# A change to a kernel

A Trainium2 kernel in raw Bass. Each change is traced through the code before it is run; then its result is given, and at the end why.

## The inputs

From the reference program:

~~~python
kernel_name = 'mk_xattn_ffn_d2_seqx_r4_2d5f15'
~~~

The reference program's inputs, by name, type and shape:

~~~text
x: float32 [8, 112, 1024]
ctx_4096: float32 [8, 375, 1024]
mask_BxSxS2_ff0: float32 [8, 112, 375]
L0_xattn_Wq: float32 [1024, 1024]
L0_xattn_bq: float32 [1024]
L0_xattn_Wk: float32 [1024, 1024]
L0_xattn_bk: float32 [1024]
L0_ffn_A: float32 [4, 16, 1024]
L0_ffn_B: float32 [4, 1024, 16]
L0_ffn_Wr: float32 [4, 1024]
L1_xattn_wq: float32 [1024, 4096]
L1_xattn_wk: float32 [1024, 1024]
L1_xattn_wv: float32 [1024, 1024]
L1_xattn_wo: float32 [4096, 1024]
L1_ffn_route_w: float32 [8, 1024]
L1_ffn_A: float32 [8, 16, 1024]
L1_ffn_Bw: float32 [8, 1024, 16]
~~~

## The kernel

This version passes the check below. Parts that the changes do not touch are left out, as marked.

~~~python
from contextlib import ExitStack
import concourse.bass as bass
from concourse import mybir
F32 = mybir.dt.float32
F32R = mybir.dt.float32r
ALU = mybir.AluOpType
ACT = mybir.ActivationFunctionType
AX = mybir.AxisListType.X
P = 128
BATCH, SEQ, DIM = 8, 112, 1024
KEYS = 375
KEYS_EVEN = 376
KEY_TILES, KEY_TILE = 3, 125
CH = DIM // P
TOK = BATCH * SEQ
HALF = TOK // 2
QUAD = HALF // SEQ
# ... lines 18 to 28 left out
def f32(ap):
    return ap.bitcast(F32)
def take_waits(eng, passed):
    eng.sem_inc(passed, 1)
class NormSems:
    def __init__(self, sem, name):
        self.moments = sem(f"{name}_moments")
        self.rstd = sem(f"{name}_rstd")
        self.normed = sem(f"{name}_normed")
        self.turned = sem(f"{name}_turned")
        self.evacuated = sem(f"{name}_evac")
class NormBuffers:
    def __init__(self, sb, name, slots):
# ... lines 42 to 45 left out
        self.xn = sb(f"{name}_xn", [SEQ, slots, DIM])
def norm_moments(dve, s, buf, n, k, x, passed):
    for h in range(2):
        dve.bn_stats(buf.stats[:, k, h, :], x[:, h * 512:(h + 1) * 512]).then_inc(s.moments, 1)
    dve.wait_ge(s.moments, 4 * n + 2)
    take_waits(dve, passed)
    dve.bn_aggr(buf.mv[:, k, :], buf.stats[:, k]).then_inc(s.moments, 1)
    dve.wait_ge(s.moments, 4 * n + 3)
    dve.tensor_scalar(buf.ve[:, k:k + 1], buf.mv[:, k, 1:2], EPS, None, ALU.add).then_inc(s.moments, 1)
def norm_rstd(pool, s, buf, n, k, minus_half):
    pool.wait_ge(s.moments, 4 * n + 4)
    pool.tensor_tensor(buf.rstd[:, k:k + 1], buf.ve[:, k:k + 1], minus_half, ALU.pow).then_inc(s.rstd, 1)
def norm_apply(dve, s, buf, n, k, x):
    dve.wait_ge(s.rstd, n + 1)
    dve.tensor_scalar(buf.xn[:, k, :], x, buf.mv[:, k, 0:1], buf.rstd[:, k:k + 1],
                      ALU.subtract, ALU.mult).then_inc(s.normed, 1)
def norm_turn(pe, s, buf, n, k, banks, ident):
    pe.wait_ge(s.normed, n + 1)
    for j in range(2):
        for c in range(4):
            ch = 4 * j + c
            last = pe.transpose(banks[j][:, c * SEQ:(c + 1) * SEQ], buf.xn[:, k, ch * P:(ch + 1) * P],
                                ident[0:SEQ, 0:SEQ])
        last.then_inc(s.turned, 1)
class LoraSems:
    def __init__(self, sem, name):
# ... lines 72 to 75 left out
        self.turned = sem(f"{name}_mturned")
# ... lines 77 to 95 left out
def lora_gates(dve, s, buf, n, mid, tri, top, softmax):
# ... lines 97 to 103 left out
    other = buf.lg[:, :].unsqueeze(1).broadcast_to(over)
    own = buf.lg[:, :].unsqueeze(2).broadcast_to(over)
# ... lines 106 to 109 left out
    dve.tensor_tensor(buf.eq[:, :, :], buf.eq[:, :, :], tri, ALU.mult).then_inc(s.chain, 1)
    dve.wait_ge(s.chain, base + 4)
    dve.tensor_tensor(buf.gt[:, :, :], buf.gt[:, :, :], buf.eq[:, :, :], ALU.add).then_inc(s.chain, 1)
    dve.wait_ge(s.chain, base + 5)
    dve.tensor_reduce(buf.rank[:, :], buf.gt[:, :, :], AX, ALU.add).then_inc(s.chain, 1)
    dve.wait_ge(s.chain, base + 6)
    if softmax:
# ... lines 117 to 120 left out
        dve.tensor_tensor(buf.exs[:, :], buf.ex[:, :], buf.sel[:, :], ALU.mult).then_inc(s.chain, 1)
        dve.wait_ge(s.chain, base + 9)
        dve.tensor_reduce(buf.tot[:, :], buf.exs[:, :], AX, ALU.add).then_inc(s.chain, 1)
# ... lines 124 to 126 left out
        dve.tensor_scalar(buf.gate[:, :], buf.exs[:, :], buf.inv[:, 0:1], L0_SCALE,
                          ALU.mult, ALU.mult).then_inc(s.gated, 1)
    else:
        dve.tensor_scalar(buf.sel[:, :], buf.rank[:, :], float(top), None, ALU.is_lt).then_inc(s.chain, 1)
        dve.wait_ge(s.chain, base + 7)
        dve.tensor_tensor(buf.gate[:, :], buf.lg[:, :], buf.sel[:, :], ALU.mult).then_inc(s.gated, 1)
    dve.wait_ge(s.gated, 2 * n + 1)
    dve.tensor_tensor(buf.mw[:, :].rearrange("t (e r) -> t e r", e=e),
                      mid[:, 0:first].rearrange("t (e r) -> t e r", e=e),
                      buf.gate[:, :].unsqueeze(2).broadcast_to([SEQ, e, RANK]), ALU.mult).then_inc(s.gated, 1)
# ... lines 137 to 139 left out
        last = pe.matmul(mid[:, 0:width], xnt[:, c, :], aw[:, c, :], start=(c == 0), stop=(c == CH - 1))
    last.then_inc(s.mid, 1)
def lora_turn(pe, s, buf, n, bank, ident, passed):
    pe.wait_ge(s.gated, 2 * n + 2)
    take_waits(pe, passed)
    pe.transpose(bank[0:buf.e * RANK, 0:SEQ], buf.mw[:, :], ident[0:SEQ, 0:SEQ]).then_inc(s.turned, 1)
def lora_up(pe, s, buf, n, banks, bw):
    pe.wait_ge(s.staged, n + 1)
    for h in range(2):
        pe.matmul(banks[h], buf.mwt[:, :], bw[:, h * 512:(h + 1) * 512],
                  start=True, stop=True).then_inc(s.up, 1)
def split_product(pe, out, stationary, moving, first, last):
    for i, (a, b) in enumerate(PASSES):
        mm = pe.matmul(out, stationary[a], moving[b], start=(first and i == 0),
                       stop=(last and i == 2))
    return mm
def build(nc, x, ctx_nat, ctx_t, mask, wq0_t, wk0, bq, bk, a0, b0, wq1, wk1, wv1, wo1, a1, b1,
          rope_q, rope_k, ident_in, tri0_in, tri1_in, out):
    kt_dram = nc.dram_tensor("k_rotated", (BATCH, GROUPS, P, KEYS_EVEN), F32, kind="Internal").ap()
    v_dram = nc.dram_tensor("v_rows", (BATCH, KEY_TILES, KEY_TILE, DIM), F32, kind="Internal").ap()
    q_dram = nc.dram_tensor("q_rotated", (HEADS, P, TOK), F32, kind="Internal").ap()
    x2_dram = nc.dram_tensor("x_after_layer0", (BATCH, SEQ, DIM), F32, kind="Internal").ap()
    with ExitStack() as outer:
        def sb(name, shape, dt=F32, ctx=outer):
            return ctx.enter_context(nc.sbuf_tensor(name, shape, dt))
        def sem(name, ctx=outer):
            return ctx.enter_context(nc.semaphore(name))
        banks = [outer.enter_context(nc.psum_tensor(f"bank{i}", [P, 512], F32)) for i in range(8)]
        k = Shared()
        k.x, k.ctx_nat, k.ctx_t, k.mask, k.ident_in, k.out = x, ctx_nat, ctx_t, mask, ident_in, out
        k.wq0_t, k.wk0, k.bq, k.bk = wq0_t, wk0, bq, bk
        k.wq1, k.wk1, k.wv1, k.wo1 = wq1, wk1, wv1, wo1
        k.a0, k.b0, k.a1, k.b1, k.tri0, k.tri1 = a0, b0, a1, b1, tri0_in, tri1_in
        k.rope_q, k.rope_k = rope_q, rope_k
        k.kt_dram, k.v_dram, k.q_dram, k.x2_dram = kt_dram, v_dram, q_dram, x2_dram
        k.banks, k.passed = banks, sem("passed")
        k.ident, k.minus_half = sb("ident", [P, P]), sb("minus_half", [SEQ, 1])
        with ExitStack() as layer0:
            k.qp = sb("qp_then_xn3", [P, CH, TOK], ctx=layer0)
            k.qb = sb("q_dot_bk", [1, TOK], ctx=layer0)
            query_phase(nc, k)
            key_phase(nc, k)
            layer0_phase(nc, k)
            query1_phase(nc, k)
        with ExitStack() as layer1:
            k.yt = sb("y_t", [P, CH, TOK], ctx=layer1)
            attention_phase(nc, k)
def buffers_of(nc, ctx):
    def sb(name, shape, dt=F32):
        return ctx.enter_context(nc.sbuf_tensor(name, shape, dt))
    def pair(name, shape):
        return [ctx.enter_context(nc.sbuf_tensor(f"{name}_{p}", shape, F32R)) for p in ("high", "low")]
    def sem(name):
        return ctx.enter_context(nc.semaphore(name))
    return sb, pair, sem
def query_phase(nc, k):
# ... lines 196 to 241 stand in the diff
            with sp.Fori(0, CH // 2) as i:
                for slot in range(2):
# ... lines 244 to 277 stand in the diff
                               scale=1.0 / 32.0).then_inc(qb_done, 1)
        @block.gpsimd
        def _(pool):
# ... lines 281 to 330 stand in the diff
                        dve.wait_ge(acc, 4 * i + 2 * t + h + 5 + 2 * CH)
                        dve.tensor_scalar(k.qp[:, bass.ds(2 * i + t, 1), h * HALF:(h + 1) * HALF],
                                          bank[2 * t + h][:, 0:HALF].unsqueeze(1), 1.0 / 32.0, None,
                                          ALU.mult).then_inc(q_done, 1)
        @block.tensor
# ... lines 336 to 369 stand in the diff
        bank = k.banks
        w = pair("wk1", [P, GROUPS, CH, P])
        w_raw = sb("wk1_raw", [P, 2, CH, P])
        ct = pair("k_ctx_t", [P, 2, CH, KEYS_EVEN])
        c_raw = sb("k_ctx_raw", [P, 2, 2, KEYS_EVEN])
        rope = sb("k_rope", [P, 2, KEYS_EVEN])
        straight, crossed = sb("k_straight", [P, 2, KEYS_EVEN]), sb("k_crossed", [P, 2, KEYS_EVEN])
        rotated = sb("k_rotated_sb", [P, 4, KEYS_EVEN])
        consts = sem("k_consts")
        w_in = [sem(f"k_w_in{i}") for i in range(2)]
        w_high = sem("k_w_high")
        w_low = sem("k_w_low")
        c_in = [sem(f"k_c_in{i}") for i in range(2)]
        c_high = sem("k_c_high")
        c_low = sem("k_c_low")
        acc = sem("k_acc")
        read = sem("k_read")
        ready = sem("k_ready")
        stored = [sem(f"k_stored{i}") for i in range(4)]
        block = ctx.enter_context(nc.Block())
        pairs = CH // 2
        def in_order(eng, start, batch):
            batch(0, 0)
            start()
            with eng.Fori(0, BATCH // 2 - 1) as i:
                batch(2 * i + 1, 1)
                batch(2 * i + 2, 0)
            batch(BATCH - 1, 1)
        @block.sync
        def _(sp):
            def load_ctx(b, slot):
                for j in range(pairs):
                    sp.wait_ge(c_low, pairs * b + j + 1)
                    sp.dma_start(c_raw[:, j % 2], k.ctx_t[b, :, 2 * j:2 * j + 2, :]).then_inc(c_in[j % 2], 16)
            def store(b):
                for g in range(GROUPS):
                    sp.wait_ge(ready, GROUPS * b + g + 3)
                    sp.dma_start(k.kt_dram[b, g], rotated[:, g % 4]).then_inc(stored[g % 4], 16)
            load_ctx(0, 0)
            sp.dma_start(rope[:, :, :], k.rope_k).then_inc(consts, 16)
            with sp.Fori(0, GROUPS // 2) as i:
                for t in range(2):
                    sp.wait_ge(w_low, 2 * i + t + 1)
                    sp.dma_start(w_raw[:, t], k.wk1[2 * i + t]).then_inc(w_in[t], 16)
            with sp.Fori(0, BATCH // 2 - 1) as i:
                load_ctx(2 * i + 1, 1)
                store(2 * i)
                load_ctx(2 * i + 2, 0)
                store(2 * i + 1)
            load_ctx(BATCH - 1, 1)
            store(BATCH - 2)
            store(BATCH - 1)
            for s in stored:
                sp.wait_ge(s, 16 + 16 * BATCH * GROUPS // 4)
        @block.scalar
        def _(act):
            def ctx_high(b, slot):
                act.wait_ge(acc, GROUPS * b + GROUPS)
                for j in range(pairs):
                    act.wait_ge(c_in[j % 2], 16 * (2 * b + j // 2) + 16)
                    act.activation(ct[0][:, slot, 2 * j:2 * j + 2, :], c_raw[:, j % 2],
                                   ACT.Copy).then_inc(c_high, 1)
            def weights_high():
                with act.Fori(0, GROUPS // 2) as i:
                    for t in range(2):
                        act.wait_ge(w_in[t], 16 * i + 16)
                        take_waits(act, k.passed)
                        act.activation(w[0][:, bass.ds(2 * i + t, 1)], w_raw[:, t:t + 1],
                                       ACT.Copy).then_inc(w_high, 1)
            in_order(act, weights_high, ctx_high)
        @block.gpsimd
        def _(pool):
            pool.sem_inc(w_low, 2)
            pool.sem_inc(c_low, 2)
            def ctx_low(b, slot):
                for j in range(pairs):
                    pool.wait_ge(c_high, pairs * b + j + 1)
                    at = ct[0][:, slot, 2 * j:2 * j + 2, :]
                    pool.tensor_tensor(ct[1][:, slot, 2 * j:2 * j + 2, :], c_raw[:, j % 2], f32(at),
                                       ALU.subtract).then_inc(c_low, 1)
            def weights_low():
                with pool.Fori(0, GROUPS // 2) as i:
                    for t in range(2):
                        pool.wait_ge(w_high, 2 * i + t + 1)
                        pool.tensor_tensor(w[1][:, bass.ds(2 * i + t, 1)], w_raw[:, t:t + 1],
                                           f32(w[0][:, bass.ds(2 * i + t, 1)]), ALU.subtract).then_inc(w_low, 1)
            in_order(pool, weights_low, ctx_low)
        @block.vector
        def _(dve):
            dve.sem_inc(read, 8)
            dve.sem_inc(ready, 2)
            for s in stored:
                dve.sem_inc(s, 16)
            dve.wait_ge(consts, 16)
            with dve.Fori(0, BATCH // 2) as i:
                for t in range(2):
                    for g in range(GROUPS):
                        n = GROUPS * (2 * i + t) + g
                        dve.wait_ge(acc, n + 17)
                        dve.wait_ge(ready, n + 1)
                        rotate(dve, bank[g][:, 0:KEYS_EVEN], rope[:, 0, :], rope[:, 1, :],
# ... lines 471 to 473 left out
                        dve.tensor_tensor(rotated[:, g % 4], straight[:, g % 2], crossed[:, g % 2],
                                          ALU.add).then_inc(ready, 1)
        @block.tensor
        def _(pe):
            pe.sem_inc(acc, 16)
            with pe.Fori(0, BATCH // 2) as i:
                for t in range(2):
                    b = 2 * i + t
                    for g in range(GROUPS):
                        pe.wait_ge(read, GROUPS * b + g + 1)
                        pe.wait_ge(w_low, g + 3)
                        for c in range(CH):
                            if g == 0 and c % 2 == 0:
                                pe.wait_ge(c_low, pairs * b + c // 2 + 3)
                            mm = split_product(pe, bank[g][:, 0:KEYS_EVEN], [p[:, g, c, :] for p in w],
                                               [p[:, t, c, :] for p in ct], c == 0, c == CH - 1)
                        mm.then_inc(acc, 1)
def rotate(dve, product, cos, sin, straight, crossed):
    half = P // 2
    dve.tensor_tensor(straight, product, cos, ALU.mult)
    dve.tensor_tensor(crossed[0:half], product[half:P], sin[half:P], ALU.mult)
    return dve.tensor_tensor(crossed[half:P], product[0:half], sin[0:half], ALU.mult)
def layer0_phase(nc, k):
    with ExitStack() as ctx:
        sb, pair, sem = buffers_of(nc, ctx)
        bank = k.banks
        score_bank, turn_bank, v_bank, row_banks, xn_banks = bank[0], bank[1], bank[2:4], bank[4:6], bank[6:8]
        width = L0_EXPERTS * RANK + L0_EXPERTS
        wv = pair("wv1", [P, CH, DIM])
        ct = pair("c_ctx_t", [P, 2, CH, KEYS_EVEN])
        c_raw = sb("c_ctx_raw", [P, 2, 2, KEYS_EVEN])
        cn = sb("ctx_rows", [P, KEY_TILES, DIM])
        xr = sb("c_x_rows", [SEQ, 2, DIM])
        qp = pair("q_prime", [P, CH, SEQ])
        qb = sb("qb_row", [1, SEQ])
        ones = sb("ones_row", [1, KEYS_EVEN])
# ... lines 510 to 516 left out
        aw, bw = sb("a0_sb", [P, CH, width]), sb("b0_sb", [L0_EXPERTS * RANK, DIM])
        tri = sb("tri0_sb", [SEQ, L0_EXPERTS, L0_EXPERTS])
        consts, ones_set = sem("c_consts"), sem("c_ones_set")
        w_in = [sem(f"c_w_in{i}") for i in range(2)]
        w_high, w_low = sem("c_w_high"), sem("c_w_low")
        c_in = [sem(f"c_c_in{i}") for i in range(2)]
        c_high, c_low = sem("c_c_high"), sem("c_c_low")
        cn_in, x_in = sem("c_cn_in"), [sem(f"c_x_in{i}") for i in range(2)]
        x_out = [sem(f"c_x_out{i}") for i in range(2)]
        q_high, q_low = sem("c_q_high"), sem("c_q_low")
# ... lines 527 to 535 left out
        def batches(eng, batch):
            with eng.Fori(0, BATCH // 2 - 1) as i:
                batch(i, 0, True)
                batch(i, 1, True)
            batch(BATCH // 2 - 1, 0, True)
            batch(BATCH // 2 - 1, 1, False)
        @block.sync
        def _(sp):
# ... lines 544 to 547 left out
            def load_rows(i, t):
                sp.wait_ge(x_out[t], 16 * i + 16)
                sp.dma_start(xr[:, t], k.x[2 * i + t]).then_inc(x_in[t], 16)
# ... lines 551 to 557 left out
            for c in range(CH):
                sp.wait_ge(w_low, c + 1)
                sp.dma_start(cn[:, c % 2, :], k.wv1[:, c, :]).then_inc(w_in[c % 2], 16)
            load_rows(0, 0)
            sp.wait_ge(w_low, CH + 2)
# ... lines 563 to 583 left out
            for t in range(2):
                sp.wait_ge(v_stored[t], 16 + 16 * 3 * BATCH)
                sp.wait_ge(x_out[t], 16 + 16 * BATCH // 2)
        @block.scalar
        def _(act):
            for s in v_stored:
                act.sem_inc(s, 16)
            act.sem_inc(v_read, 2)
            def ctx_high(b, slot, js):
                for j in js:
                    act.wait_ge(c_in[j % 2], 16 * (2 * b + j // 2) + 16)
                    act.activation(ct[0][:, slot, 2 * j:2 * j + 2, :], c_raw[:, j % 2],
                                   ACT.Copy).then_inc(c_high, 1)
            def query_high(b):
                act.activation(qp[0][:, :, :], k.qp[:, :, bass.ds(SEQ * b, SEQ)], ACT.Copy).then_inc(q_high, 1)
                act.activation(qb[:, :], k.qb[:, bass.ds(SEQ * b, SEQ)], ACT.Copy).then_inc(q_high, 1)
            query_high(0)
            ctx_high(0, 0, range(pairs))
            for c in range(CH):
                act.wait_ge(w_in[c % 2], 16 * (c // 2) + 16)
                act.activation(wv[0][:, c, :], cn[:, c % 2, :], ACT.Copy).then_inc(w_high, 1)
            def batch(i, t, ahead):
                b = 2 * i + t
                def read_v(p):
                    act.wait_ge(v_acc, 6 * b + p + 1)
                    act.wait_ge(v_stored[p % 2], 16 * (3 * b + p // 2) + 16)
                    act.activation(v_out[:, p % 2], v_bank[p % 2][0:KEY_TILE, :], ACT.Copy).then_inc(v_read, 1)
                act.wait_ge(maxed, b + 1)
                act.activation(e[:, 0:KEYS], score_bank[0:SEQ, 0:KEYS], ACT.Exp, bias=nmax[:, :],
                               accum_out=total[:, :]).then_inc(exped, 1)
                if ahead:
                    query_high(b + 1)
# ... lines 616 to 619 left out
                act.activation(et[:, :, :], turn_bank[0:KEY_TILE, 0:KEY_TILES * SEQ].rearrange(
                    "p (c t) -> p c t", c=KEY_TILES), ACT.Copy).then_inc(e_staged, 1)
# ... lines 622 to 625 left out
                for j in range(2):
                    act.wait_ge(s2.turned, 2 * b + j + 1)
                    act.activation(xnt[:, 4 * j:4 * j + 4, :],
                                   xn_banks[j][:, 0:HALF].rearrange("p (c t) -> p c t", c=4),
                                   ACT.Copy).then_inc(s2.evacuated, 1)
                read_v(3)
                act.wait_ge(sl.chain, 11 * b + 8)
                act.activation(lora.ex[:, :], lora.lg[:, :], ACT.Exp, bias=lora.nmax[:, :]).then_inc(sl.gate_exp, 1)
                read_v(4)
                act.wait_ge(sl.turned, b + 1)
                act.activation(lora.mwt[:, :], turn_bank[0:L0_EXPERTS * RANK, 0:SEQ],
                               ACT.Copy).then_inc(sl.staged, 1)
                read_v(5)
                for j in range(2):
                    act.wait_ge(s3.turned, 2 * b + j + 1)
                    take_waits(act, k.passed)
                    act.activation(k.qp[:, 4 * j:4 * j + 4, bass.ds(SEQ * b, SEQ)],
                                   xn_banks[j][:, 0:HALF].rearrange("p (c t) -> p c t", c=4),
                                   ACT.Copy).then_inc(s3.evacuated, 1)
            batches(act, batch)
        @block.gpsimd
        def _(pool):
            pool.sem_inc(w_low, 2)
            pool.sem_inc(c_low, 2)
            def ctx_low(b, slot):
                for j in range(pairs):
                    pool.wait_ge(c_high, pairs * b + j + 1)
                    pool.tensor_tensor(ct[1][:, slot, 2 * j:2 * j + 2, :], c_raw[:, j % 2],
                                       f32(ct[0][:, slot, 2 * j:2 * j + 2, :]), ALU.subtract).then_inc(c_low, 1)
            def query_low(b):
                pool.wait_ge(q_high, 2 * b + 1)
                pool.tensor_tensor(qp[1][:, :, :], k.qp[:, :, bass.ds(SEQ * b, SEQ)], f32(qp[0][:, :, :]),
                                   ALU.subtract).then_inc(q_low, 1)
            query_low(0)
            ctx_low(0, 0)
            for c in range(CH):
                pool.wait_ge(w_high, c + 1)
                pool.tensor_tensor(wv[1][:, c, :], cn[:, c % 2, :], f32(wv[0][:, c, :]),
                                   ALU.subtract).then_inc(w_low, 1)
            def batch(i, t, ahead):
                b = 2 * i + t
                if ahead:
                    query_low(b + 1)
                    ctx_low(b + 1, 1 - t)
                norm_rstd(pool, s2, ln2, b, 0, k.minus_half[:, :])
                norm_rstd(pool, s3, ln3, b, 0, k.minus_half[:, :])
            batches(pool, batch)
        @block.vector
        def _(dve):
            for s in x_out:
                dve.sem_inc(s, 16)
            dve.memset(ones[:, :], 1.0).then_inc(ones_set, 1)
            dve.wait_ge(consts, 48)
            def batch(i, t, ahead):
# ... lines 680 to 686 left out
                dve.wait_ge(x_in[t], 16 * i + 16)
                for h in range(2):
                    dve.wait_ge(attended, 2 * b + h + 1)
                    cols = slice(h * 512, (h + 1) * 512)
                    dve.scalar_tensor_tensor(out=xr[:, t, cols], in0=row_banks[h][0:SEQ, :], scalar=inv[:, 0:1],
                                             in1=xr[:, t, cols], op0=ALU.mult,
                                             op1=ALU.add).then_inc(attn_added, 1)
                dve.wait_ge(attn_added, 2 * b + 2)
                norm_moments(dve, s2, ln2, b, 0, xr[:, t], k.passed)
                norm_apply(dve, s2, ln2, b, 0, xr[:, t])
                lora_gates(dve, sl, lora, b, score_bank[0:SEQ], tri[:, :, :], L0_TOP, True)
                for h in range(2):
                    dve.wait_ge(sl.up, 2 * b + h + 1)
                    cols = slice(h * 512, (h + 1) * 512)
                    dve.tensor_tensor(xr[:, t, cols], row_banks[h][0:SEQ, :], xr[:, t, cols],
                                      ALU.add).then_inc(sl.added, 1)
                dve.wait_ge(sl.added, 2 * b + 2)
                norm_moments(dve, s3, ln3, b, 0, xr[:, t], k.passed)
                norm_apply(dve, s3, ln3, b, 0, xr[:, t])
            batches(dve, batch)
        @block.tensor
        def _(pe):
            pe.wait_ge(ones_set, 1)
            pe.wait_ge(consts, 48)
            def batch(i, t, ahead):
                b = 2 * i + t
                def v_piece(p):
                    kt, h = divmod(p, 2)
                    pe.wait_ge(v_read, 6 * b + p + 1)
                    for c in range(CH):
                        if p == 0:
                            pe.wait_ge(w_low, c + 3)
                        mm = split_product(pe, v_bank[p % 2][0:KEY_TILE, :],
                                           [q[:, t, c, kt * KEY_TILE:(kt + 1) * KEY_TILE] for q in ct],
                                           [q[:, c, h * 512:(h + 1) * 512] for q in wv], c == 0, c == CH - 1)
                    mm.then_inc(v_acc, 1)
                pe.wait_ge(q_low, b + 1)
                pe.wait_ge(q_high, 2 * b + 2)
                for c in range(CH):
                    if c % 2 == 0:
                        pe.wait_ge(c_low, pairs * b + c // 2 + 3)
                    split_product(pe, score_bank[0:SEQ, 0:KEYS_EVEN], [q[:, c, :] for q in qp],
                                  [q[:, t, c, :] for q in ct], c == 0, False)
                pe.matmul(score_bank[0:SEQ, 0:KEYS_EVEN], qb[:, :], ones[:, :], start=False,
# ... lines 731 to 733 left out
                for kt in range(KEY_TILES):
                    mm = pe.transpose(turn_bank[0:KEY_TILE, kt * SEQ:(kt + 1) * SEQ],
                                      e[:, kt * KEY_TILE:(kt + 1) * KEY_TILE], k.ident[0:SEQ, 0:SEQ])
                mm.then_inc(e_turned, 1)
# ... lines 738 to 740 left out
                for h in range(2):
                    for kt in range(KEY_TILES):
                        mm = pe.matmul(row_banks[h][0:SEQ, :], et[:, kt, :],
                                       cn[0:KEY_TILE, kt, h * 512:(h + 1) * 512],
                                       start=(kt == 0), stop=(kt == KEY_TILES - 1))
                    mm.then_inc(attended, 1)
                v_piece(2)
                norm_turn(pe, s2, ln2, b, 0, xn_banks, k.ident)
                v_piece(3)
                pe.wait_ge(s2.evacuated, 2 * b + 2)
                lora_mid(pe, sl, b, score_bank[0:SEQ], xnt, aw)
                v_piece(4)
                lora_turn(pe, sl, lora, b, turn_bank, k.ident, k.passed)
                lora_up(pe, sl, lora, b, [r[0:SEQ, :] for r in row_banks], bw)
                v_piece(5)
                norm_turn(pe, s3, ln3, b, 0, xn_banks, k.ident)
            batches(pe, batch)
def query1_phase(nc, k):
    with ExitStack() as ctx:
        sb, pair, sem = buffers_of(nc, ctx)
        bank = k.banks
        xn = pair("xn3", [P, CH, TOK])
        raw = sb("wq1_raw", [P, 2, CH, P])
        w = pair("wq1", [P, 2, CH, P])
        rope = sb("q_rope", [P, 2, SEQ])
        straight, crossed = sb("q_straight", [P, 2, HALF]), sb("q_crossed", [P, 2, HALF])
        rotated = sb("q_rotated_sb", [P, 4, HALF])
# ... lines 768 to 770 left out
        w_high = sem("d_w_high")
        w_low = sem("d_w_low")
        acc = sem("d_acc")
        read = sem("d_read")
# ... lines 775 to 778 left out
        def _(sp):
            sp.dma_start(rope[:, :, :], k.rope_q).then_inc(consts, 16)
            def load_w(i, t):
                sp.wait_ge(w_low, 2 * i + t + 1)
                sp.dma_start(raw[:, t], k.wq1[2 * i + t]).then_inc(w_in[t], 16)
            def store(i):
                for t in range(2):
                    for h in range(2):
                        sp.wait_ge(ready, 4 * i + 2 * t + h + 3)
                        sp.dma_start(k.q_dram[2 * i + t, :, h * HALF:(h + 1) * HALF],
# ... lines 789 to 799 left out
        def _(act):
            for c in range(CH):
                act.activation(xn[0][:, c, :], k.qp[:, c, :], ACT.Copy).then_inc(x_high, 1)
            with act.Fori(0, HEADS // 2) as i:
                for t in range(2):
                    act.wait_ge(w_in[t], 16 * i + 16)
                    act.wait_ge(acc, 4 * i + 2 * t + 2)
                    act.activation(w[0][:, t], raw[:, t], ACT.Copy).then_inc(w_high, 1)
        @block.gpsimd
        def _(pool):
            pool.sem_inc(w_low, 2)
            with pool.Fori(0, HEADS // 2) as i:
                for t in range(2):
                    pool.wait_ge(w_high, 2 * i + t + 1)
                    pool.tensor_tensor(w[1][:, t], raw[:, t], f32(w[0][:, t]), ALU.subtract).then_inc(w_low, 1)
        @block.vector
        def _(dve):
            dve.sem_inc(read, 4)
            dve.sem_inc(ready, 2)
            for s in stored:
                dve.sem_inc(s, 16)
            for c in range(CH):
                dve.wait_ge(x_high, c + 1)
                dve.tensor_tensor(xn[1][:, c, :], k.qp[:, c, :], f32(xn[0][:, c, :]),
                                  ALU.subtract).then_inc(x_low, 1)
# ... lines 825 to 828 left out
            with dve.Fori(0, HEADS // 2) as i:
                for t in range(2):
                    for h in range(2):
                        n = 4 * i + 2 * t + h
                        dve.wait_ge(acc, n + 5)
# ... lines 834 to 838 left out
                        dve.tensor_tensor(rotated[:, 2 * t + h], straight[:, h], crossed[:, h],
                                          ALU.add).then_inc(ready, 1)
        @block.tensor
        def _(pe):
            pe.sem_inc(acc, 4)
            with pe.Fori(0, HEADS // 2) as i:
                for t in range(2):
                    pe.wait_ge(w_low, 2 * i + t + 3)
                    for h in range(2):
                        pe.wait_ge(read, 4 * i + 2 * t + h + 1)
                        for c in range(CH):
                            if t == 0 and h == 0:
                                pe.wait_ge(x_low, c + 1)
                            mm = split_product(pe, bank[2 * t + h][:, 0:HALF], [q[:, t, c, :] for q in w],
                                               [q[:, c, h * HALF:(h + 1) * HALF] for q in xn],
                                               c == 0, c == CH - 1)
                        mm.then_inc(acc, 1)
def attention_phase(nc, k):
    with ExitStack() as ctx:
        sb, pair, sem = buffers_of(nc, ctx)
        bank = k.banks
# ... lines 860 to 880 left out
        inverted, normed = sem("e_inverted"), sem("e_normed")
        turned, pt_high, pt_low = sem("e_turned"), sem("e_pt_high"), sem("e_pt_low")
# ... lines 883 to 929 left out
        def _(act):
            def copy(dst, src, done):
                act.activation(dst, src, ACT.Copy).then_inc(done, 1)
# ... lines 933 to 956 left out
            def step(s, u, g):
                last = known(s) and s >= STEPS - 4
                more = not (last and s + 1 >= STEPS)
                for c in range(KEY_TILES):
                    act.wait_ge(turned, 3 * s + c + 1)
# ... lines 962 to 981 left out
        def _(pool):
            def low(dst, src, high, done):
                pool.tensor_tensor(dst, src, f32(high), ALU.subtract).then_inc(done, 1)
# ... lines 985 to 1013 left out
        def _(dve):
            dve.memset(k.yt[:, :, :], 0.0).then_inc(y_added, 2)
            dve.wait_ge(mask_in, 16)
            def mask_scores(s, u, heads):
                t = u % 2
                for h in heads:
                    dve.wait_ge(scored, 4 * s + h + 1)
                    if not (known(s) and s < 2):
                        dve.wait_ge(turned, 3 * s - 3)
                    take_waits(dve, k.passed)
# ... lines 1024 to 1027 left out
                    dve.tensor_scalar(nm[:, t, h:h + 1], mx[:, t, h:h + 1], -1.0, None,
                                      ALU.mult).then_inc(negated, 1)
            def normalise(s, u):
# ... lines 1031 to 1034 left out
                for h in range(H):
                    dve.tensor_scalar(s_buf[:, t, h, :], s_buf[:, t, h, :], inv[:, t, h:h + 1], None,
                                      ALU.mult).then_inc(normed, 1)
            def add_y(s, u, t):
                tile, at = y_tile(s, u, t)
# ... lines 1040 to 1045 left out
            def step(s, u, g):
# ... lines 1047 to 1063 left out
                at = (slice(None), (u // 4) % 2, slice(None), slice((u % 4) * SEQ, (u % 4 + 1) * SEQ))
# ... lines 1065 to 1073 left out
        def _(pe):
# ... lines 1075 to 1082 left out
            def project(s, u, t):
# ... lines 1084 to 1088 left out
                for h in range(H):
                    mm = split_product(pe, y_bank[t][:, 0:HALF],
# ... lines 1091 to 1094 left out
            def step(s, u, g):
# ... lines 1096 to 1101 left out
                for c in range(KEY_TILES):
                    if not (known(s) and s < 1):
                        pe.wait_ge(pt_low, 3 * s - 3 + c + 1)
                    for h in range(H):
                        mm = pe.transpose(p_bank[c][0:KEY_TILE, h * SEQ:(h + 1) * SEQ],
# ... lines 1107 to 1118 left out
                for c in range(KEY_TILES):
                    pe.wait_ge(pt_low, 3 * s + c + 1)
                    mm = split_product(pe, o_bank[:, 0:HALF], [x[:, t, c, :] for x in v],
# ... lines 1122 to 1129 left out
def final_phase(nc, k, sb, sem, block, y_added, y_of_quad):
    bank = k.banks
    y_banks, xn_banks, mid_bank, turn_bank, up_banks = bank[0:2], bank[2:4], bank[4], bank[5], bank[6:8]
    width = L1_EXPERTS * RANK + L1_EXPERTS
    SLOTS = 5
    xr = sb("f_x_rows", [SEQ, SLOTS, DIM])
    ln = NormBuffers(sb, "ln4", 2)
# ... lines 1137 to 1141 left out
    x_in = [sem(f"f_x_in{i}") for i in range(SLOTS)]
# ... lines 1143 to 1183 left out
    def round_of_vectors(dve, r):
        if (b := stage(r, 0)) is not None:
            x = xr[:, b % SLOTS]
            dve.wait_ge(x_in[b % SLOTS], 16 * (b // SLOTS) + 16)
            for h in range(2):
                dve.wait_ge(y_turned, 2 * b + h + 1)
                cols = slice(h * 512, (h + 1) * 512)
# ... lines 1191 to 1200 left out
        if (b := stage(r, 3)) is not None:
            x = xr[:, b % SLOTS]
            for h in range(2):
                dve.wait_ge(sl.up, 2 * b + h + 1)
                cols = slice(h * 512, (h + 1) * 512)
                dve.tensor_tensor(x[:, cols], up_banks[h][0:SEQ, :], x[:, cols],
                                  ALU.add).then_inc(sl.added, 1)
    def round_of_products(pe, r):
# ... lines 1209 to 1212 left out
        if (b := stage(r, 0)) is not None:
            pe.wait_ge(y_added, y_of_quad[b // QUAD])
            for h in range(2):
                if b:
                    pe.wait_ge(x_summed, 2 * b - 1 + h)
                for c in range(4):
                    mm = pe.transpose(y_banks[h][0:SEQ, c * P:(c + 1) * P],
# ... lines 1220 to 1247 left out
def kernel(x, ctx_4096, mask_BxSxS2_ff0, L0_xattn_Wq, L0_xattn_bq, L0_xattn_Wk, L0_xattn_bk, L0_ffn_A, L0_ffn_B,
# ... lines 1249 to 1252 left out
    def rows(a):
        return np.ascontiguousarray(a)
# ... lines 1255 to 1257 left out
    def tiles(w):
        w = np.asarray(w)
        return rows(w.reshape(CH, P, w.shape[1] // P, P).transpose(2, 1, 0, 3))
# ... lines 1261 to 1287 left out
~~~

## The check

Each version is built for the chip and then run in the instruction-level simulator with its race detector on. The run must end, and the outputs must be finite and agree with the reference within bounds. A version can fail by a data race, a semaphore race, a deadlock, NaN or inf, wrong values, a read of memory that it has not written, or a refusal by the build. The simulator fills memory that was never written with NaN and refuses most reads of bytes that still belong to an earlier tile.

## Change 1, to the kernel above

~~~diff
--- before.py
+++ after.py
@@ -196,46 +196,49 @@
     with ExitStack() as ctx:
         sb, pair, sem = buffers_of(nc, ctx)
         bank = k.banks
-        x_rows = sb("b_x_rows", [SEQ, 2, DIM])
+        XS = 4
+        x_rows = sb("b_x_rows", [SEQ, XS, DIM])
         ln = NormBuffers(sb, "ln1", 2)
         xn = pair("xn1", [P, CH, TOK])
         qt = pair("q0_t", [P, CH, TOK])
         raw = sb("w0_raw", [P, 2, CH, P])
         w = pair("w0", [P, 2, CH, P])
         bq_sb, bk_sb = sb("bq_sb", [P, CH]), sb("bk_sb", [P, CH])
-        bkp = pair("bk", [P, CH])
+        dots = sb("q_dot_terms", [P, TOK])
+        ones = sb("b_ones", [P, P])
         consts = sem("b_consts")
-        x_in = [sem(f"b_x_in{i}") for i in range(2)]
+        x_in = [sem(f"b_x_in{i}") for i in range(XS)]
         s1 = NormSems(sem, "ln1")
         xn_low = sem("b_xn_low")
-        half_set = sem("b_half_set")
         w_in = [sem(f"b_w_in{i}") for i in range(2)]
         w_high = sem("b_w_high")
         w_low = sem("b_w_low")
         acc = sem("b_acc")
         q_high = sem("b_q_high")
         q_done = sem("b_q_done")
-        bk_high, bk_low = sem("b_bk_high"), sem("b_bk_low")
+        dotted = sem("b_dotted")
+        ones_set, half_set = sem("b_ones_set"), sem("b_half_set")
         qb_acc, qb_done = sem("b_qb_acc"), sem("b_qb_done")
+        FIRST = ((0, 0), (1, 0), (0, 1), (1, 1))
         block = ctx.enter_context(nc.Block())
         @block.sync
         def _(sp):
-            def load_x(i, slot):
-                sp.dma_start(x_rows[:, slot, :], k.x[i]).then_inc(x_in[slot], 16)
+            def load_x(n):
+                if n >= XS:
+                    sp.wait_ge(s1.normed, n - XS + 1)
+                sp.dma_start(x_rows[:, n % XS, :], k.x[n]).then_inc(x_in[n % XS], 16)
             def load_w(tiles, i, n, slot):
                 sp.wait_ge(w_low, n + 1)
                 sp.dma_start(raw[:, slot], tiles[i]).then_inc(w_in[slot], 16)
-            load_x(0, 0)
-            load_x(1, 1)
+            load_x(0)
+            load_x(1)
             sp.dma_start(k.ident[:, :], k.ident_in).then_inc(consts, 16)
             sp.dma_start(bq_sb[:, :], k.bq).then_inc(consts, 16)
             sp.dma_start(bk_sb[:, :], k.bk).then_inc(consts, 16)
             load_w(k.wq0_t, 0, 0, 0)
             load_w(k.wq0_t, 1, 1, 1)
-            with sp.Fori(1, BATCH // 2) as i:
-                for slot in range(2):
-                    sp.wait_ge(s1.normed, 2 * i + slot - 1)
-                    load_x(2 * i + slot, slot)
+            for n in range(2, BATCH):
+                load_x(n)
             with sp.Fori(1, CH // 2) as i:
                 for slot in range(2):
                     load_w(k.wq0_t, 2 * i + slot, 2 * i + slot, slot)
@@ -244,34 +247,45 @@
                     load_w(k.wk0, 2 * i + slot, 2 * i + slot + CH, slot)
         @block.scalar
         def _(act):
-            def weight_high(i, slot):
+            def weight_high(i, slot, used):
                 act.wait_ge(w_in[slot], 16 * i + 16)
-                act.wait_ge(acc, 4 * i + 2 * slot + 2)
+                act.wait_ge(acc, used)
                 act.activation(w[0][:, slot], raw[:, slot], ACT.Copy).then_inc(w_high, 1)
+            def rows_high(n):
+                for j in range(2):
+                    act.wait_ge(s1.turned, 2 * n + j + 1)
+                    act.activation(xn[0][:, 4 * j:4 * j + 4, SEQ * n:SEQ * (n + 1)],
+                                   bank[4 + 2 * (n % 2) + j][:, 0:HALF].rearrange("p (c t) -> p c t", c=4),
+                                   ACT.Copy).then_inc(s1.evacuated, 1)
+            def query_high(unit, i, t, h):
+                act.wait_ge(acc, unit + 5)
+                take_waits(act, k.passed)
+                act.activation(qt[0][:, bass.ds(2 * i + t, 1), h * HALF:(h + 1) * HALF],
+                               bank[2 * t + h][:, 0:HALF].unsqueeze(1), ACT.Identity,
+                               bias=bq_sb[:, bass.ds(2 * i + t, 1)]).then_inc(q_high, 1)
+            weight_high(0, 0, 4)
+            weight_high(0, 1, 4)
+            for n in range(QUAD):
+                rows_high(n)
             act.wait_ge(consts, 48)
-            act.activation(bkp[0][:, :], bk_sb[:, :], ACT.Copy).then_inc(bk_high, 1)
-            weight_high(0, 0)
-            weight_high(0, 1)
-            with act.Fori(0, BATCH // 2) as i:
-                for slot in range(2):
-                    for j in range(2):
-                        act.wait_ge(s1.turned, 4 * i + 2 * slot + j + 1)
-                        take_waits(act, k.passed)
-                        act.activation(xn[0][:, 4 * j:4 * j + 4, bass.ds(SEQ * (2 * i + slot), SEQ)],
-                                       bank[4 + 2 * slot + j][:, 0:HALF].rearrange("p (c t) -> p c t", c=4),
-                                       ACT.Copy).then_inc(s1.evacuated, 1)
-            with act.Fori(0, CH // 2) as i:
+            query_high(0, 0, *FIRST[0])
+            rows_high(QUAD)
+            rows_high(QUAD + 1)
+            query_high(1, 0, *FIRST[1])
+            rows_high(QUAD + 2)
+            rows_high(QUAD + 3)
+            query_high(2, 0, *FIRST[2])
+            weight_high(1, 0, 7)
+            query_high(3, 0, *FIRST[3])
+            weight_high(1, 1, 8)
+            with act.Fori(1, CH // 2) as i:
                 for t in range(2):
                     for h in range(2):
-                        act.wait_ge(acc, 4 * i + 2 * t + h + 5)
-                        take_waits(act, k.passed)
-                        act.activation(qt[0][:, bass.ds(2 * i + t, 1), h * HALF:(h + 1) * HALF],
-                                       bank[2 * t + h][:, 0:HALF].unsqueeze(1), ACT.Identity,
-                                       bias=bq_sb[:, bass.ds(2 * i + t, 1)]).then_inc(q_high, 1)
-                    weight_high(i + 1, t)
-            with act.Fori(0, CH // 2 - 1) as i:
+                        query_high(4 * i + 2 * t + h, i, t, h)
+                    weight_high(i + 1, t, 4 * i + 2 * t + 6)
+            with act.Fori(CH // 2 + 1, CH) as i:
                 for t in range(2):
-                    weight_high(i + 1 + CH // 2, t)
+                    weight_high(i, t, 4 * i + 2 * t + 2)
             act.wait_ge(qb_acc, 2)
             for h in range(2):
                 act.activation(k.qb[0:1, h * HALF:(h + 1) * HALF], bank[4 + h][0:1, 0:HALF], ACT.Copy,
@@ -281,50 +295,65 @@
             pool.sem_inc(w_low, 2)
             pool.memset(k.minus_half[:, :], -0.5).then_inc(half_set, 1)
             pool.wait_ge(half_set, 1)
-            with pool.Fori(0, BATCH // 2) as i:
+            def weight_low(i, slot):
+                pool.wait_ge(w_high, 2 * i + slot + 1)
+                pool.tensor_tensor(w[1][:, slot], raw[:, slot], f32(w[0][:, slot]),
+                                   ALU.subtract).then_inc(w_low, 1)
+            for n in range(BATCH):
+                norm_rstd(pool, s1, ln, n, n % 2, k.minus_half[:, :])
+                if n in (1, 3):
+                    weight_low(0, n // 2)
+            with pool.Fori(1, CH) as i:
                 for slot in range(2):
-                    norm_rstd(pool, s1, ln, 2 * i + slot, slot, k.minus_half[:, :])
-            pool.wait_ge(bk_high, 1)
-            pool.tensor_tensor(bkp[1][:, :], bk_sb[:, :], f32(bkp[0][:, :]), ALU.subtract).then_inc(bk_low, 1)
-            with pool.Fori(0, CH) as i:
-                for slot in range(2):
-                    pool.wait_ge(w_high, 2 * i + slot + 1)
-                    pool.tensor_tensor(w[1][:, slot], raw[:, slot], f32(w[0][:, slot]),
-                                       ALU.subtract).then_inc(w_low, 1)
+                    weight_low(i, slot)
         @block.vector
         def _(dve):
             dve.sem_inc(q_done, 4)
             dve.sem_inc(xn_low, 4)
-            def turned_low(i, slot):
+            dve.memset(ones[:, :], 1.0).then_inc(ones_set, 1)
+            dve.memset(dots[:, :], 0.0).then_inc(dotted, 1)
+            def moments(n):
+                dve.wait_ge(x_in[n % XS], 16 * (n // XS) + 16)
+                norm_moments(dve, s1, ln, n, n % 2, x_rows[:, n % XS, :], k.passed)
+            def rows_low(n):
                 for j in range(2):
-                    dve.wait_ge(s1.evacuated, 4 * i + 2 * slot + j + 1)
-                    at = bass.ds(SEQ * (2 * i + slot), SEQ)
+                    dve.wait_ge(s1.evacuated, 2 * n + j + 1)
+                    at = slice(SEQ * n, SEQ * (n + 1))
                     dve.tensor_tensor(xn[1][:, 4 * j:4 * j + 4, at],
-                                      bank[4 + 2 * slot + j][:, 0:HALF].rearrange("p (c t) -> p c t", c=4),
+                                      bank[4 + 2 * (n % 2) + j][:, 0:HALF].rearrange("p (c t) -> p c t", c=4),
                                       f32(xn[0][:, 4 * j:4 * j + 4, at]), ALU.subtract).then_inc(xn_low, 1)
-            def rows(i, slot):
-                n = 2 * i + slot
-                dve.wait_ge(x_in[slot], 16 * i + 16)
-                norm_moments(dve, s1, ln, n, slot, x_rows[:, slot, :], k.passed)
-                norm_apply(dve, s1, ln, n, slot, x_rows[:, slot, :])
-            rows(0, 0)
-            rows(0, 1)
-            with dve.Fori(0, BATCH // 2 - 1) as i:
-                for slot in range(2):
-                    turned_low(i, slot)
-                    rows(i + 1, slot)
-            turned_low(BATCH // 2 - 1, 0)
-            turned_low(BATCH // 2 - 1, 1)
-            with dve.Fori(0, CH // 2) as i:
+            moments(0)
+            for n in range(BATCH):
+                if n + 1 < BATCH:
+                    moments(n + 1)
+                if n >= 2:
+                    dve.wait_ge(s1.turned, 2 * n - 2)
+                norm_apply(dve, s1, ln, n, n % 2, x_rows[:, n % XS, :])
+                if n >= 1:
+                    rows_low(n - 1)
+            rows_low(BATCH - 1)
+            def query_low(unit, i, t, h):
+                cols = slice(h * HALF, (h + 1) * HALF)
+                at = (slice(None), bass.ds(2 * i + t, 1), cols)
+                dve.wait_ge(q_high, unit + 1)
+                dve.scalar_tensor_tensor(
+                    out=qt[1][at], in0=bank[2 * t + h][:, 0:HALF].unsqueeze(1),
+                    scalar=bq_sb[:, bass.ds(2 * i + t, 1)], in1=f32(qt[0][at]),
+                    op0=ALU.add, op1=ALU.subtract).then_inc(q_done, 1)
+                for part in range(2):
+                    if part == 1:
+                        dve.wait_ge(q_done, unit + 5)
+                    dve.wait_ge(dotted, 2 * unit + part + 1)
+                    dve.scalar_tensor_tensor(
+                        out=dots[:, cols].unsqueeze(1), in0=f32(qt[part][at]),
+                        scalar=bk_sb[:, bass.ds(2 * i + t, 1)], in1=dots[:, cols].unsqueeze(1),
+                        op0=ALU.mult, op1=ALU.add).then_inc(dotted, 1)
+            for unit, (t, h) in enumerate(FIRST):
+                query_low(unit, 0, t, h)
+            with dve.Fori(1, CH // 2) as i:
                 for t in range(2):
                     for h in range(2):
-                        dve.wait_ge(q_high, 4 * i + 2 * t + h + 1)
-                        cols = slice(h * HALF, (h + 1) * HALF)
-                        dve.scalar_tensor_tensor(
-                            out=qt[1][:, bass.ds(2 * i + t, 1), cols],
-                            in0=bank[2 * t + h][:, 0:HALF].unsqueeze(1), scalar=bq_sb[:, bass.ds(2 * i + t, 1)],
-                            in1=f32(qt[0][:, bass.ds(2 * i + t, 1), cols]),
-                            op0=ALU.add, op1=ALU.subtract).then_inc(q_done, 1)
+                        query_low(4 * i + 2 * t + h, i, t, h)
             with dve.Fori(0, CH // 2) as i:
                 for t in range(2):
                     for h in range(2):
@@ -336,34 +365,41 @@
         def _(pe):
             pe.sem_inc(acc, 4)
             pe.wait_ge(consts, 48)
-            with pe.Fori(0, BATCH // 2) as i:
-                for slot in range(2):
-                    pe.wait_ge(xn_low, 4 * i + 2 * slot + 2)
-                    norm_turn(pe, s1, ln, 2 * i + slot, slot, bank[4 + 2 * slot:6 + 2 * slot], k.ident)
-            def tile(n, t, moving):
-                pe.wait_ge(w_low, n + 3)
-                for h in range(2):
-                    pe.wait_ge(q_done, 2 * n + h + 1)
-                    for c in range(CH):
-                        mm = split_product(pe, bank[2 * t + h][:, 0:HALF], [p[:, t, c, :] for p in w],
-                                           [p[:, c, h * HALF:(h + 1) * HALF] for p in moving],
-                                           c == 0, c == CH - 1)
-                    mm.then_inc(acc, 1)
-            pe.wait_ge(xn_low, 4 + 2 * BATCH)
-            with pe.Fori(0, CH // 2) as i:
+            def turn(n):
+                pe.wait_ge(xn_low, 2 * n + 2)
+                norm_turn(pe, s1, ln, n, n % 2, bank[4 + 2 * (n % 2):6 + 2 * (n % 2)], k.ident)
+            def half_tile(unit, t, h, moving):
+                pe.wait_ge(q_done, unit + (2 if (t, h) == (0, 1) else 1))
+                for c in range(CH):
+                    mm = split_product(pe, bank[2 * t + h][:, 0:HALF], [p[:, t, c, :] for p in w],
+                                       [p[:, c, h * HALF:(h + 1) * HALF] for p in moving],
+                                       c == 0, c == CH - 1)
+                mm.then_inc(acc, 1)
+            def tiles(i, first_tile, moving):
                 for t in range(2):
-                    tile(2 * i + t, t, xn)
+                    n = 2 * i + t + first_tile
+                    pe.wait_ge(w_low, n + 3)
+                    for h in range(2):
+                        half_tile(2 * n + h, t, h, moving)
+            for n in range(QUAD):
+                turn(n)
+            for unit, (t, h) in enumerate(FIRST):
+                pe.wait_ge(w_low, t + 3)
+                pe.wait_ge(xn_low, 4 + (1 + h) * BATCH)
+                half_tile(unit, t, h, xn)
+                if h == 0:
+                    turn(QUAD + 2 * t)
+                    turn(QUAD + 2 * t + 1)
+            with pe.Fori(1, CH // 2) as i:
+                tiles(i, 0, xn)
             pe.wait_ge(q_done, 4 + 2 * CH)
             with pe.Fori(0, CH // 2) as i:
-                for t in range(2):
-                    tile(2 * i + t + CH, t, qt)
-            pe.wait_ge(bk_low, 1)
+                tiles(i, CH, qt)
+            pe.wait_ge(ones_set, 1)
             for h in range(2):
-                for c in range(CH):
-                    mm = split_product(pe, bank[4 + h][:, 0:HALF],
-                                       [p[:, c:c + 1].broadcast_to([P, P]) for p in bkp],
-                                       [p[:, c, h * HALF:(h + 1) * HALF] for p in qt], c == 0, c == CH - 1)
-                mm.then_inc(qb_acc, 1)
+                pe.wait_ge(dotted, 1 + 4 * CH)
+                pe.matmul(bank[4 + h][:, 0:HALF], ones[:, :], dots[:, h * HALF:(h + 1) * HALF],
+                          start=True, stop=True).then_inc(qb_acc, 1)
 def key_phase(nc, k):
     with ExitStack() as ctx:
         sb, pair, sem = buffers_of(nc, ctx)
~~~

### Trace

1. Hunks in order.
- Buffers: `x_rows` goes from 2 to 4 slots, `bkp` goes, and `dots` [128, 896] and `ones` [128, 128] come. `x_in` has 4 semaphores. `dotted` and `ones_set` are new, `bk_high` and `bk_low` go, and `FIRST` gives a (t, h) order.
- SP: `load_x(n)` is unrolled with waits on `s1.normed`.
- ACT: weights 0 and 1 come first, then `rows_high` interleaved with `query_high`, with explicit `used` thresholds on `acc`.
- Pool: `weight_low(0, ·)` is placed inside the norm loop.
- DVE: `moments` runs one row ahead, and `query_low` also accumulates into `dots`.
- PE: four turns, then four units in `FIRST` order with the other turns between them. The bias dot becomes one matmul per half on banks 4 and 5.

2. Space in bytes per partition: ident and minus_half 516, `qp` 28672, `qb` 3584, `x_rows` 16384, ln xn 8192 and about 128 of small columns, `xn` pair 57344, `qt` pair 57344, `raw` 8192, `w` pair 16384, the biases 64, `dots` 3584, `ones` 512. The total is about 200,900. The Trainium skill (SBUF) gives about 208 KiB usable, 212,992. It fits.

3. `x_rows`. Row 4 goes to slot 0 after `wait_ge(s1.normed, 1)`, so `norm_apply(0)` is done. Row 7 waits for 4, so row 3 is done. The DVE waits for `x_in[n % XS]` at 16*(n//4)+16: row 3 gives 16, row 4 gives 32, row 7 gives 32. Each second load is issued after the first was consumed, so no semaphore has two DMAs in flight.

4. Does running `moments` ahead overwrite a live column? `moments(2)` writes `mv[:, 0]` after `norm_apply(0)`, with no `rows_low` between them. `norm_apply(0)` only reads it. `bn_aggr` for row 2 first waits for `s.moments` 10, raised by `bn_stats` instructions queued behind `norm_apply(0)`. Pool writes `rstd[:, 0]` for row 2 only after `s.moments` 12, from a still later DVE instruction. The skill's PSUM page calls the VectorE queue strict FIFO, and `rotate` in the passing code returns only its third instruction for a semaphore that must cover all three. `ve[:, 0]` was read by Pool for row 0, and `norm_apply(0)` waited for `rstd` 1. This closes.

5. `moments` counts: two `bn_stats`, one `bn_aggr` and one add, 4 per row in row order. Pool waits for 4n+4, and for n = 0 that is 4. Increments of row 1 only push it higher.

6. `ln.xn` has two slots. Row n overwrites the slot of n-2 after `s1.turned` reaches 2n-2. For n = 2 that is 2, turn 0 whole; for n = 7 it is 12, turns 0 to 5. The right slot is free each time.

7. Banks 4 to 7. `turn(n)` waits for `xn_low` 2n+2. With the initial 4, `rows_low(n-2)` ends at 4+2(n-1) = 2n+2. `rows_low` waits for `evacuated` 2n+j+1, so ACT has left that bank before the DVE enters. ACT waits for `turned` 2n+j+1. No two engines meet in a bank.

8. First units. `xn_low` for h = 0 is 4+8 = 12, rows 0 to 3 with columns 0 to 447. For h = 1 it is 20, all eight rows. Rows 4 and 5 are written from column 448 on, disjoint from what units 0 and 1 read.

9. Bank reuse under the new order. Units 0, 1, 2, 3 use banks 0, 2, 1, 3.
- Unit 4, bank 0, needs unit 0 read: `q_done` 5, and the wait is 5.
- Unit 5, bank 1, needs unit 2: 7, and the (0, 1) case waits for 5+2 = 7.
- Unit 6, bank 2, needs unit 1: 6, and it waits for 7.
- Unit 7 needs 8 and waits for 8.
- Middle: unit 9 waits for 11, units up to 6, all issued earlier.
- Key half: after `wait_ge(q_done, 4 + 2 * CH)` = 20, unit 17 asks for 19 and unit 19 for 20. Unit 21 asks for 23, unit 18 read, which is before it.

10. Weight slots. `weight_high(1, 0, 7)` needs units 0 and 2 finished: 4+3 = 7. `weight_high(1, 1, 8)` needs units 1 and 3: 8. In the loop, i = 1, t = 0 gives 10, units 0 to 5, so tile 2 is done. i = 3, t = 1 gives 20, so tile 7 is done. In the second loop i = 5, t = 0 gives 22, units 16 and 17. i = 7, t = 1 gives 32, units 26 and 27 of tile 13. `w[1]` follows through `w_high`. `raw` is reloaded only on `w_low` n+1, the low part of tile n-2. Pool's first tiles wait for `w_high` 1 and 2, and its loop from i = 1 for 3 onward.

11. Deadlock question: ACT's `query_high(0)` stands before `rows_high(4)`.
- Unit 0 needs `rows_low(3)`, which the DVE does at n = 4 after `moments(5)` and `turned` 6. Row 5 loads on `normed` 2, and `turn(3)` needs only `xn_low` 8 and `normed` 4.
- Unit 0 then completes and ACT passes to rows 4 and 5.
- At n = 5 the DVE wants `turned` 8, then evacuation of row 4; `turn(4)` follows unit 0.
- At n = 6 it wants `turned` 10 and row 5.
- Unit 1 needs `w_low` 4, which Pool gives after row 3's rstd. Then `turn(6)` wants `xn_low` 14 and `turn(7)` wants 16, both reached by `rows_low(5)`.
- At n = 7 `turned` 12 is turn 5, and rows 6 and 7 follow `query_high(1)`. Unit 2 then has `xn_low` 20.
- SP's row loads precede the later weights, and row 7 needs only `normed` 4. Nothing closes a cycle.

12. `acc` for `query_high(unit)` is unit+5, and PE completes units in the same order. On the DVE `query_low` waits for `q_high` unit+1 in that order too, so the bank and column pairs agree.

13. `dots`. The memset raises `dotted` to 1. Unit u, part p waits for 2u+p+1. The last (15, 1) waits for 32 and raises it to 33, and PE waits for 1+4*8 = 33. Part 1 reads `qt[1]` after `q_done` u+5 = 4+(u+1), its own write. `bk_sb` is covered because `q_high` 1 follows ACT's `wait_ge(consts, 48)`.

14. Operands: all are SBUF, shaped [128, 1, 448], from partition 0, with an fp32 [128, 1] scalar. The final matmul is fp32, 448 columns, one bank, `start=True`. Its result is the sum over partitions of bk*(high+low), the former dot product. Banks 4 and 5 were last read by `rows_low(6)`, before `dotted` 33, and ACT's reads precede that. ACT then reads partition 0 after `qb_acc` 2.

15. `take_waits` vanished from `rows_high`, whose slices are now static. The static evacuation of `s2.turned` in `layer0_phase` has none either, and `query_high` keeps it. Two waits before one DVE instruction also occur before `rotate`. How the builder folds waits is not printed.

16. Forecast: every count, bank and slot checked agrees. The riskiest access is unit 5 on bank 1 after the reordered `FIRST`, closed by `unit + (2 if (t, h) == (0, 1) else 1)`. The early `mv` and `rstd` rewrite comes next, closed by the waits for `s.moments` 10 and 12, which VectorE raises behind `norm_apply(0)`. A pass is expected.

Verdict before the run: it passes the check (chance of passing: 88 in 100).

### Result

The version passed the check.

## Why change 1 passed

A near version was refused by the build:

~~~text
ValueError: I-311 (InstTensorTensor): ins[0], tensor 'bank4', is in PSUM, which the Pool engine (nc.gpsimd) cannot read or write, and the compiler refuses it. Issue this instruction on nc.vector or nc.scalar, or give it a tensor in SBUF
  line 180, in build: query_phase(nc, k)
  line 292, in query_phase: @block.gpsimd
  line 314, in _: rows_low(n - 1)
  line 302, in rows_low: pool.tensor_tensor(xn[1][:, 4 * j:4 * j + 4, at],
~~~

From that version to this one (the hunks that bear on the fault; 4 others are left out):

~~~diff
--- before.py
+++ after.py
@@ -293,14 +294,6 @@
         def _(pool):
             pool.sem_inc(w_low, 2)
-            pool.sem_inc(xn_low, 4)
             pool.memset(k.minus_half[:, :], -0.5).then_inc(half_set, 1)
             pool.wait_ge(half_set, 1)
-            def rows_low(n):
-                for j in range(2):
-                    pool.wait_ge(s1.evacuated, 2 * n + j + 1)
-                    at = slice(SEQ * n, SEQ * (n + 1))
-                    pool.tensor_tensor(xn[1][:, 4 * j:4 * j + 4, at],
-                                       bank[4 + 2 * (n % 2) + j][:, 0:HALF].rearrange("p (c t) -> p c t", c=4),
-                                       f32(xn[0][:, 4 * j:4 * j + 4, at]), ALU.subtract).then_inc(xn_low, 1)
             def weight_low(i, slot):
                 pool.wait_ge(w_high, 2 * i + slot + 1)
@@ -309,10 +302,6 @@
             for n in range(BATCH):
                 norm_rstd(pool, s1, ln, n, n % 2, k.minus_half[:, :])
-                if n == 2:
-                    weight_low(0, 0)
-                if n >= 1:
-                    rows_low(n - 1)
-            weight_low(0, 1)
-            rows_low(BATCH - 1)
+                if n in (1, 3):
+                    weight_low(0, n // 2)
             with pool.Fori(1, CH) as i:
                 for slot in range(2):
@@ -321,9 +310,17 @@
         def _(dve):
             dve.sem_inc(q_done, 4)
+            dve.sem_inc(xn_low, 4)
             dve.memset(ones[:, :], 1.0).then_inc(ones_set, 1)
             dve.memset(dots[:, :], 0.0).then_inc(dotted, 1)
             def moments(n):
-                dve.wait_ge(x_in[n % 2], 16 * (n // 2) + 16)
-                norm_moments(dve, s1, ln, n, n % 2, x_rows[:, n % 2, :], k.passed)
+                dve.wait_ge(x_in[n % XS], 16 * (n // XS) + 16)
+                norm_moments(dve, s1, ln, n, n % 2, x_rows[:, n % XS, :], k.passed)
+            def rows_low(n):
+                for j in range(2):
+                    dve.wait_ge(s1.evacuated, 2 * n + j + 1)
+                    at = slice(SEQ * n, SEQ * (n + 1))
+                    dve.tensor_tensor(xn[1][:, 4 * j:4 * j + 4, at],
+                                      bank[4 + 2 * (n % 2) + j][:, 0:HALF].rearrange("p (c t) -> p c t", c=4),
+                                      f32(xn[0][:, 4 * j:4 * j + 4, at]), ALU.subtract).then_inc(xn_low, 1)
             moments(0)
             for n in range(BATCH):
@@ -332,5 +329,8 @@
                 if n >= 2:
                     dve.wait_ge(s1.turned, 2 * n - 2)
-                norm_apply(dve, s1, ln, n, n % 2, x_rows[:, n % 2, :])
+                norm_apply(dve, s1, ln, n, n % 2, x_rows[:, n % XS, :])
+                if n >= 1:
+                    rows_low(n - 1)
+            rows_low(BATCH - 1)
             def query_low(unit, i, t, h):
                 cols = slice(h * HALF, (h + 1) * HALF)
~~~

The rule comes from the message and from the Trainium skill's PSUM page: the Pool engine has no access to PSUM. The place most easily broken is the low half of the turned rows, which reads a transpose bank. In this version `dve.tensor_tensor(xn[1][:, 4 * j:4 * j + 4, at],` issues it, with `bank[4 + 2 * (n % 2) + j]` as its one PSUM input; `xn[0]` and `xn[1]` are SBUF. Pool keeps `norm_rstd` and `weight_low`, whose operands (`raw`, `w`, and the norm columns) are SBUF.

The near version had `pool.tensor_tensor(xn[1]...` with that bank, and the build refused its `ins[0]`, tensor `bank4`, at I-311, reached through `rows_low(n - 1)`. The differing lines move `rows_low` and the `sem_inc(xn_low, 4)` to the DVE. The near version's two-slot `x_rows` and other waits were therefore not run.

On the DVE the order also holds. `rows_low(n)` waits for `s1.evacuated` 2n+j+1, after ACT has read the bank. `turn(n)` waits for `xn_low` 2n+2, which is 4 plus two increments for each row up to n-2, so the bank has been read by both engines before PE rewrites it.

The trace in hindsight. The forecast was right. Step 7 decided it for the banks: `xn_low` 2n+2 and `evacuated` 2n+j+1 recount correctly with the DVE as reader. It did not say why the reader cannot be Pool, and step 14 covers the `dots` operands and the final matmul, not this read. Recounted: 200,900 bytes in step 2, `q_done` 7 for unit 5 in step 9, `acc` 10, 20, 22 and 32 in step 10, `dotted` 33 in step 13. Step 4 leaned partly on the semaphore attached to `rotate`, in left-out lines, and step 15 on how the builder folds waits. The pass settles both for the simulator and build; the early rewrite of `mv` on a chip stays not run.

To carry over. When an elementwise instruction is moved between engines to balance load, check each operand's memory: one that reads a PSUM bank cannot go to Pool. Then recount the semaphore that frees the bank.
